# A change to a kernel

A Trainium2 kernel in raw Bass. Each change is traced through the code before it is run; then its result is given, and at the end why.

## The inputs

From the reference program:

~~~python
kernel_name = 'mk_prb_d2_jaxref_r4_0341c4'
~~~

The reference program's inputs, by name, type and shape:

~~~text
L0_attn_hidden_states: float32 [1, 4096, 256]
L0_attn_c_attn_w: float32 [256, 768]
L0_attn_c_attn_b: float32 [768]
L0_attn_c_proj_w: float32 [256, 256]
L0_attn_c_proj_b: float32 [256]
L0_ffn_kernel: bfloat16 [256, 256]
L0_ffn_input_scale: float32 [1]
L0_ffn_kernel_scale: float32 [1]
L0_ffn_bias: bfloat16 [256]
L1_attn_Wqkv: float32 [256, 768]
L1_attn_Wproj: float32 [256, 256]
L1_ffn_n1_w: float32 [256]
L1_ffn_n2_w: float32 [256]
L1_ffn_wq: float32 [256, 256]
L1_ffn_wk: float32 [256, 256]
L1_ffn_wv: float32 [256, 256]
L1_ffn_wo: float32 [256, 256]
L1_ffn_qn_w: float32 [16]
L1_ffn_kn_w: float32 [16]
L1_ffn_gate_w: float32 [4, 256]
L1_ffn_e0_up: float32 [512, 256]
L1_ffn_e0_down: float32 [256, 512]
L1_ffn_e1_w1: float32 [512, 256]
L1_ffn_e1_w2: float32 [512, 256]
L1_ffn_e1_down: float32 [256, 512]
L1_ffn_e2_l1: float32 [512, 256]
L1_ffn_e2_l2: float32 [512, 512]
L1_ffn_e2_l3: float32 [512, 512]
L1_ffn_e2_l4: float32 [256, 512]
L1_ffn_e3_down: float32 [256, 256]
L1_ffn_e3_up: float32 [512, 256]
L1_ffn_e3_out: float32 [256, 512]
~~~

## The kernel

This version passes the check below. Parts that the changes do not touch are left out, as marked.

~~~python
from contextlib import ExitStack
import numpy as np
import concourse.bass as bass
from concourse import mybir
F32 = mybir.dt.float32
BF16 = mybir.dt.bfloat16
F16 = mybir.dt.float16
U32 = mybir.dt.uint32
F32R = mybir.dt.float32r
ALU = mybir.AluOpType
ACT = mybir.ActivationFunctionType
AX = mybir.AxisListType
P = 128
TOKENS, DIM = 4096, 256
HEADS, HEAD_DIM = 16, 16
STRIP = 512
STRIPS = TOKENS // STRIP
BLOCKS = STRIP // P
DC = DIM // P
GROUP = 4
GROUPS = HEADS // GROUP
GCOL = 32
# ... lines 23 to 27 left out
PAIRS = GROUP // 2
SCALE = HEAD_DIM ** -0.5
STRIDE = 8
NSTR = TOKENS // STRIDE
# ... lines 32 to 61 left out
def _build(nc, ctx, d, out):
# ... lines 63 to 74 left out
    v_d = [scratch(f"v_scratch{a}", (GROUPS, TOKENS, GROUP * GCOL)) for a in range(3)]
# ... lines 76 to 100 left out
    with ExitStack() as st1:
# ... lines 102 to 145 left out
        def embed_sp():
# ... lines 147 to 162 left out
            for s in range(STRIPS):
# ... lines 164 to 169 left out
                for g in range(GROUPS):
                    dst = v_d[0][g, s * STRIP:(s + 1) * STRIP, :].rearrange("(b p) n -> p b n", p=P)
                    sp.dma_start(dst, ves[s % 2][:, :, g * GROUP * GCOL:(g + 1) * GROUP * GCOL]).then_inc(v_stored[s % 2], 16)
# ... lines 173 to 178 left out
        def embed_pe():
# ... lines 180 to 190 left out
            for s in range(STRIPS):
                high_low = xt[s % 2]
                pe.wait_ge(xt_split, s + 1)
                for b in range(BLOCKS):
                    tok = slice(b * P, (b + 1) * P)
# ... lines 196 to 281 left out
        def embed_dve():
# ... lines 283 to 351 left out
            for s in range(STRIPS):
                vt = ves[s % 2]
                for half in range(2):
# ... lines 355 to 357 left out
                    for i in range(2):
                        b = 2 * half + i
                        dve.tensor_tensor(
                            vt[:, b, :].rearrange("p (h n) -> p h n", n=GCOL)[:, :, 0:HEAD_DIM],
# ... lines 362 to 400 left out
                m.then_inc(based, 1)
            pool.wait_ge(weights_in, 7 * 16)
            base(0)
            for s in range(STRIPS):
                if s + 1 < STRIPS:
                    base(s + 1)
        embed_sp()
        embed_pe()
        embed_act()
        embed_dve()
        embed_pool()
        stage_end([(gemm8_done, 2 * STRIPS), (y_copied, 2 * STRIPS), (summed, 2 * STRIPS), (part_low_set, 2 * STRIPS), (ones_stored, 16),
                   (v_stored[0], 64 * 4), (v_stored[1], 64 * 4), (parts_stored, 32 * STRIPS),
                   (base_stored[0], 16 * 3), (base_stored[1], 16 * 3), (base_stored[2], 16 * 2)])
    queries_in, ao_stored = [sem(f"queries_in{i}") for i in range(8)], [sem(f"aos_stored{i}") for i in range(2)]
    pv_copied, negated = sem("pv_copied"), sem("negated")
    def attend(jobs, stage, splits, past):
        sparse = jobs == (0,)
        held = 4 if sparse else 7
        groups = [(a, g) for a in jobs for g in range(GROUPS)]
        units = [(a, g, j if n % 2 == 0 else STRIPS - 1 - j) for n, (a, g) in enumerate(groups) for j in range(STRIPS)]
        sizes = [NSTR // P + 1 if sparse else BLOCKS * (j + 1) for _, _, j in units]
        ends = list(np.cumsum(sizes).tolist())
        total = ends[-1]
        def merged(n):
            return not sparse and units[n][2] >= MERGE_FROM
        def tiles_of(n):
            j = units[n][2]
            if sparse:
                return [("strided", 2 * i + odd, b) for i in range(PAIRS) for b in range(BLOCKS) for odd in range(2)] + [
                    ("local", odd, b) for b in range(0, BLOCKS, 2) for odd in range(2)]
            if not merged(n):
                return [(kc, 2 * i + odd, b) for kc in range(j + 1) for i in range(PAIRS) for b in range(BLOCKS) for odd in range(2)]
            merges = [(2 * i + odd, b) for odd in range(2) for i in range(PAIRS) for b in range(BLOCKS)]
            plain = [[(kc, 2 * i + odd, b) for kc in range(2, j + 1) for i in range(PAIRS) for b in range(BLOCKS)] for odd in range(2)]
            quads = sizes[n]
            tiles, begun, ended = [], 0, 0
            for quad in range(quads):
                over = begun
                if begun < len(merges) and quad * len(merges) // (quads - 1) >= begun:
                    h, b = merges[begun]
                    tiles += [plain[1 - h % 2].pop(0), ("minus", h, b)]
                    begun += 1
                else:
                    tiles += [plain[0].pop(0), plain[1].pop(0)]
                if ended < over:
                    h, b = merges[ended]
                    tiles += [("over", h, b), plain[1 - h % 2].pop(0)]
                    ended += 1
                else:
                    tiles += [plain[0].pop(0), plain[1].pop(0)]
            return tiles
        def lead(n):
            if sparse:
                return sizes[0] + 2
            if n >= len(units) - STRIPS:
                return sizes[n] + 4
            return min(max(sizes) + 4, 10 + int((2 * BLOCKS * (ends[n] - sizes[n])) ** 0.5))
        order = []
        ahead = [(n, t) for n in range(len(units)) for t in tiles_of(n)]
        at = 0
        def emit_tiles(goal):
            nonlocal at
            while at < min(goal, len(ahead)):
                n, tile = ahead[at]
                first_tile = at == 0 or ahead[at - 1][0] != n
                if first_tile:
                    order.append(("queries", n + 1, None))
                order.append(("tile", n, tile))
                of_unit = at - 4 * (ends[n] - sizes[n])
                if of_unit == 5 and n >= 1:
                    order.append(("hand", n - 1, None))
                at += 1
                if at == 4 * ends[n]:
                    order.append(("negate", n, None))
                    if n == len(units) - 1:
                        order.append(("hand", n, None))
        for n in range(len(units)):
            emit_tiles(4 * (ends[n] - sizes[n] + lead(n)))
            emit_tiles(4 * ends[n] + 6)
# ... lines 481 to 496 stand in the diff
            if kind in ("tile", "hand", "out"):
                user = kind, n, what
                side_at[user] = len(side_at)
                side_users.append(user)
                if kind == "tile" and what[0] == "minus":
                    minus_at[n, what[1:]] = len(minus_at)
                else:
                    freed_at[user] = len(freed_at)
                if kind == "tile" and what[0] == "over":
                    over_at[n, what[1:]] = len(over_at)
                if kind == "tile" and what[0] in ("strided", units[n][2]):
                    masked_at[n, what] = len(masked_at)
        masked_tiles, over_tiles = list(masked_at), list(over_at)
        assert over_tiles == list(minus_at)
        with ExitStack() as st:
            keys_in, values_in, str_in = ([sem(f"{k}_{stage}_in{i}") for i in range(2)] for k in ("keys", "values", "strided"))
            first_keys_in = sem(f"first_keys_{stage}_in")
            masks_in, bias_set = sem(f"masks_{stage}_in"), sem(f"after_bias_{stage}_set")
            side_filled, side_freed = sem(f"side_filled_{stage}"), sem(f"side_freed_{stage}")
            scored, exp_done, weighed = (sem(f"{k}_{stage}") for k in ("scored", "exp_done", "weighed"))
            split_done = sem(f"split_{stage}")
            compacted = sem("strided_keys_set") if sparse else None
            negkeys_set, exceeded = (None, None) if sparse else (sem("negkeys_set"), sem("exceeded"))
            keys = [sbuf(st, f"keys_{stage}_{i}", [P, PAIRS, TOKENS], F32R) for i in range(2)]
            values = [sbuf(st, f"values_{stage}_{i}", [P, TOKENS // P, GROUP * GCOL]) for i in range(2)]
            queries = [sbuf(st, f"queries_{stage}_{i}", [P, PAIRS, STRIP], F32R) for i in range(held)]
            probs = [sbuf(st, f"probs_{stage}_{i}", [P, 2, STRIP]) for i in range(4)]
            maxes = [sbuf(st, f"maxes_{stage}_{i}", [P, GROUP * BLOCKS, STRIPS]) for i in range(2)]
            neg = sbuf(st, f"neg_{stage}", [P, GROUP * BLOCKS])
            neg_parts = [sbuf(st, f"neg_parts_{stage}_{i}", [P, 2, MROWS, PAIRS, BLOCKS], F32R) for i in range(2)]
            neg_rows = [sbuf(st, f"neg_rows_{stage}_{i}", [MROWS * GROUP * BLOCKS, P], F32R) for i in range(2)]
            outs = [sbuf(st, f"outs_{stage}_{i}", [P, STRIP]) for i in range(2)]
            recips = [sbuf(st, f"recips_{stage}_{i}", [P, BLOCKS, GROUP]) for i in range(2)]
            aos = [sbuf(st, f"aos_{stage}_{i}", [P, BLOCKS, GROUP * HEAD_DIM]) for i in range(2)]
            masks = []
            masked_scores = [sbuf(st, f"masked_scores_{stage}_{i}", [P, STRIP]) for i in range(2)]
            if not sparse:
                negkeys = [sbuf(st, f"negkeys_{i}", [P, PAIRS, STRIP], F32R) for i in range(2)]
                excess = [sbuf(st, f"excess_{i}", [P, STRIP]) for i in range(2)]
                causal_add = sbuf(st, "causal_add", [P, STRIP], BF16)
                eye2 = sbuf(st, "eye2_bf", [P, 2, P], BF16)
                tri_key2 = sbuf(st, "tri_key2", [P, 2, P], BF16)
                halves = [(eye2, "c_ident_bf"), (tri_key2, "c_tri_key")]
            if sparse:
                after_add = sbuf(st, "after_add", [P, 2 * NSTR - P // STRIDE], F16)
                str_keys = [sbuf(st, f"str_keys_{i}", [P, PAIRS, NSTR], F32R) for i in range(2)]
                str_values = [sbuf(st, f"str_values_{i}", [P, NSTR // P, GROUP * GCOL]) for i in range(2)]
                mask_q = sbuf(st, "mask_q", [P, P // STRIDE], F16)
                eye2 = sbuf(st, "eye2_h", [P, 2, P], F16)
                mask_k2 = sbuf(st, "mask_k2", [P, 2, 2 * P * STRIDE - STRIP], F16)
                after_bias = sbuf(st, "after_bias", [P, 1])
                tri0_q2 = sbuf(st, "tri0_q2", [P, 2, P], F16)
                tri0_k2 = sbuf(st, "tri0_k2", [P, 2, P], F16)
                masks = [(mask_q, "c_mask_q")]
                halves = [(eye2, "c_ident_h"), (mask_k2, "c_mask_k"), (tri0_q2, "c_tri0_q"), (tri0_k2, "c_tri0_k")]
            mask_loads = len(masks) + 2 * len(halves) + 4
            def load_keys(queue, group, tokens, loaded):
                a, g = groups[group]
                for odd in range(2):
                    for i, (_, part) in enumerate(TERMS):
                        src = parts_d[a][part][DIM + g * GROUP * HEAD_DIM:DIM + (g + 1) * GROUP * HEAD_DIM, tokens]
                        first_row = odd * HALF + i * HEAD_DIM
                        queue.dma_start(keys[group % 2][first_row:first_row + HEAD_DIM, :, tokens].bitcast(F32),
                                        src.rearrange("(h o e) t -> o e h t", o=2, e=HEAD_DIM)[odd]).then_inc(loaded, 16)
            def load_values(queue, group):
                a, g = groups[group]
                queue.dma_start(values[group % 2][:], v_d[a][g].rearrange("(b p) n -> p b n", p=P)).then_inc(values_in[group % 2], 16)
                if sparse:
                    queue.dma_start(str_values[group % 2][:], v_d[a][g].rearrange("(c p e) n -> p c e n", p=P, e=STRIDE)
                                    [:, :, STRIDE - 1, :]).then_inc(str_in[group % 2], 16)
            def attend_sp():
                def load_queries(n):
                    a, g, j = units[n]
                    if n >= held:
                        sp.wait_ge(weighed, ends[n - held])
                    for odd in range(2):
                        for i, (part, _) in enumerate(TERMS):
                            src = parts_d[a][part][g * GROUP * HEAD_DIM:(g + 1) * GROUP * HEAD_DIM, j * STRIP:(j + 1) * STRIP]
                            first_row = odd * HALF + i * HEAD_DIM
                            sp.dma_start(queries[n % held][first_row:first_row + HEAD_DIM, :, :].bitcast(F32),
# ... lines 577 to 592 left out
                if sparse:
                    load_keys(sp, 0, slice(0, TOKENS), first_keys_in)
                    load_queries(0)
                else:
                    load_keys(sp, 0, slice(0, STRIP), first_keys_in)
                    load_queries(0)
                for kind, n, what in order:
                    if kind == "queries" and n < len(units):
                        load_queries(n)
                    elif kind == "unit" and n < len(splits[2]):
                        load_split(n)
                    elif kind == "hand":
                        sp.wait_ge(side_freed, freed_at[kind, n, what] + 1)
# ... lines 606 to 609 left out
                    elif kind == "out":
                        a, g, j = units[n]
                        sp.wait_ge(side_freed, freed_at[kind, n, what] + 1)
                        cols = slice(g * GROUP * HEAD_DIM, (g + 1) * GROUP * HEAD_DIM)
                        sp.dma_start(rows_of(ao_d[a], j)[:, :, cols], aos[n % 2][:]).then_inc(ao_stored[n % 2], 16)
            def wait_keys(n):
                group = n // STRIPS
                if group == 0:
                    pe.wait_ge(first_keys_in, 96)
                    if not sparse and n >= 1:
                        pe.wait_ge(keys_in[0], 96)
                else:
                    pe.wait_ge(keys_in[group % 2], 96 * (group // 2 + (1 if group % 2 or not sparse else 0)))
            def attend_pe():
                def rows(h, n):
                    return slice(h % 2 * HALF, h % 2 * HALF + n)
                def add_masks(banks, mask, start, stop):
                    for part in range(2):
                        for odd, bank in banks:
                            own = slice(odd * HALF, (odd + 1) * HALF)
# ... lines 630 to 635 left out
                for kind, n, what in order:
                    if kind not in ("tile", "hand", "out", "unit", "score", "weigh"):
                        continue
# ... lines 639 to 641 left out
                    if kind in ("tile", "hand", "out"):
                        e = side_at[kind, n, what]
# ... lines 644 to 647 left out
                                pe.wait_ge(side_freed, freed_at[user] + 1)
                            else:
                                pe.wait_ge(exceeded, minus_at[user[1], user[2][1:]] + 1)
                    if kind == "tile":
                        kc, h, b = what
                        if what == tiles_of(n)[0]:
                            pe.wait_ge(queries_in[n % 8], 128 * ((past + n) // 8) + 96)
                            wait_keys(n)
                            if sparse:
                                pe.wait_ge(compacted, 2 * (n // STRIPS + 1))
                        if kc == "strided":
                            m = pe.matmul(bank, q[rows(h, TROWS), h // 2, b * P:(b + 1) * P], str_keys[n // STRIPS % 2][rows(h, TROWS), h // 2, :],
                                          start=True, stop=True)
                        elif kc == "local":
                            add_masks([(h, bank)], tri0_q2, True, False)
                            for i in range(PAIRS):
                                for block in (b, b + 1):
                                    own, col = j * STRIP + block * P, (2 * i + block - b) * P
                                    m = pe.matmul(bank[:, col:col + P], q[rows(h, TROWS), i, block * P:(block + 1) * P],
                                                  k[rows(h, TROWS), i, own:own + P], start=False, stop=(i == PAIRS - 1 and block > b))
                        elif kc == "minus":
                            if h == 0 and b == 0:
                                pe.wait_ge(negkeys_set, 2 * (n // STRIPS + 1))
                            pe.matmul(bank, q[rows(h, TROWS), h // 2, b * P:(b + 1) * P], k[rows(h, TROWS), h // 2, 0:STRIP],
                                      start=True, stop=False)
                            m = pe.matmul(bank, q[rows(h, TROWS), h // 2, b * P:(b + 1) * P],
                                          negkeys[n // STRIPS % 2][rows(h, TROWS), h // 2, :], start=False, stop=True)
                        elif kc == "over":
                            m = pe.matmul(bank, q[rows(h, TROWS), h // 2, b * P:(b + 1) * P], k[rows(h, TROWS), h // 2, STRIP:2 * STRIP],
                                          start=True, stop=True)
                        else:
                            width = (b + 1) * P if kc == j else STRIP
                            m = pe.matmul(bank[:, 0:width], q[rows(h, TROWS), h // 2, b * P:(b + 1) * P],
                                          k[rows(h, TROWS), h // 2, kc * STRIP:kc * STRIP + width], start=True, stop=True)
                        m.then_inc(side_filled, 1)
                    elif kind == "hand":
                        pe.wait_ge(negated, past + n + 1)
                        pe.transpose(bank[0:MROWS * GROUP * BLOCKS, 0:P], neg_parts[n % 2][:].bitcast(F32).rearrange("p o s h b -> p (o s h b)"),
                                     ident[:]).then_inc(side_filled, 1)
                    elif kind == "out":
                        pe.wait_ge(pv_copied, past + n + 1)
                        for b in range(BLOCKS):
                            m = pe.transpose(bank[:, b * P:(b + 1) * P], outs[n % 2][:, b * P:(b + 1) * P], ident[:])
                        m.then_inc(side_filled, 1)
                    elif kind == "unit":
                        pe.wait_ge(queries_in[n % 8], 128 * ((past + n) // 8 + 1))
                    elif kind == "score":
                        m_at, c, h = what
                        i = 2 * m_at + h // 2
                        at2 = 2 * (i % 2)
                        if h % 2 == 0 and i >= 2:
                            pe.wait_ge(exp_done, i - 1)
                        if h % 2 == 0:
                            continue
                        pair = [psum[:, at2, :], psum[:, at2 + 1, :]]
                        if not sparse:
                            diagonal = c >= BLOCKS * j
                            first_col = max(0, c - BLOCKS * j) * P
                            for odd in range(2):
                                own, full = rows(odd, SROWS), pair[odd]
                                m = pe.matmul(full[:, first_col:STRIP], k[own, h // 2, c * P:(c + 1) * P], q[own, h // 2, first_col:STRIP],
                                              start=True, stop=not diagonal)
                            if diagonal:
                                m = add_masks([(odd, full[:, first_col:first_col + P]) for odd, full in enumerate(pair)], tri_key2, False, True)
                        elif c < NSTR // P:
                            before = j * STRIP - c * P * STRIDE
                            partly = -STRIP < before < P * STRIDE
                            for odd in range(2):
                                own, full = rows(odd, SROWS), pair[odd]
                                m = pe.matmul(full, str_keys[n // STRIPS % 2][own, h // 2, c * P:(c + 1) * P], q[own, h // 2, :],
                                              start=True, stop=not partly)
                            if partly:
                                m = add_masks(list(enumerate(pair)), mask_k2[:, :, before:before + STRIP], False, True)
                        else:
                            add_masks(list(enumerate(pair)), tri0_k2, True, False)
                            for b in range(BLOCKS):
                                at = j * STRIP + b * P
                                for odd, full in enumerate(pair):
                                    own = rows(odd, SROWS)
                                    m = pe.matmul(full[:, b * P:(b + 1) * P], k[own, h // 2, at:at + P], q[own, h // 2, b * P:(b + 1) * P],
# ... lines 728 to 735 stand in the diff
                            if n >= 1:
# ... lines 737 to 755 stand in the diff
                        act.wait_ge(first_keys_in, 96)
                        act.wait_ge(masks_in, 16 * mask_loads)
                    else:
                        act.wait_ge(keys_in[group % 2], 96 * (group // 2 + group % 2))
                    if group >= 2:
                        act.wait_ge(weighed, ends[STRIPS * (group - 1) - 1])
                    for odd in range(2):
                        own = slice(odd * HALF, odd * HALF + SROWS)
                        act.activation(str_keys[group % 2][own, :, :], keys[group % 2][own, :, STRIDE - 1::STRIDE].bitcast(F32),
                                       ACT.Copy).then_inc(compacted, 1)
                if sparse:
                    compact(0)
                    act.wait_ge(bias_set, 1)
                for kind, n, what in order:
                    if kind == "queries":
                        continue
                    a, g, j = units[n]
                    if kind == "unit" and sparse and n % STRIPS == STRIPS - 3 and n // STRIPS + 1 < len(groups):
                        compact(n // STRIPS + 1)
                    elif kind == "tile" and what[0] == "minus":
                        e, i = side_at[kind, n, what], minus_at[n, what[1:]]
                        act.wait_ge(side_filled, e + 1)
                        if i >= 2:
                            last_n, (h, b) = over_tiles[i - 2]
                            act.wait_ge(side_freed, freed_at["tile", last_n, ("over", h, b)] + 1)
                        act.activation(excess[i % 2][:], psum[:, 5 + e % 3, :], ACT.Relu).then_inc(exceeded, 1)
                    elif kind == "score" and what[2] % 2 == 1:
                        m_at, c, h = what
                        first_col = 0 if sparse else max(0, c - BLOCKS * j) * P
                        hidden = sparse and c < NSTR // P and j * STRIP - c * P * STRIDE <= -STRIP
                        extra = {"bias": after_bias[:, 0:1]} if hidden else {}
                        i = 2 * m_at + h // 2
                        at2 = 2 * (i % 2)
                        act.wait_ge(scored, i + 1)
                        if i >= 4 and h == 1:
# ... lines 791 to 797 stand in the diff
                        act.activation(outs[n % 2][:], psum[:, 4, :], ACT.Copy).then_inc(pv_copied, 1)
            def attend_dve():
                if sparse:
                    dve.memset(after_bias[:], NEG0 * SCALE).then_inc(bias_set, 1)
                    chain.then(dve.memset(after_add[:, 0:NSTR - P // STRIDE], 0.0))
                    chain.then(dve.memset(after_add[:, NSTR:], NEG0))
                    dve.wait_ge(masks_in, 16 * mask_loads)
                    chain.then(dve.tensor_copy(after_add[:, NSTR - P // STRIDE:NSTR], mask_q[:]))
                else:
                    chain.then(dve.memset(causal_add[:], 0.0))
                    chain.settle()
                    chain.then(dve.tensor_copy(causal_add[:, STRIP - P:STRIP], tri_query[:]))
                chain.settle()
                for kind, n, what in order:
                    if kind == "tile":
                        kc, h, b = what
                        a, g, j = units[n]
                        e = side_at[kind, n, what]
                        bank, mx = psum[:, 5 + e % 3, :], maxes[n % 2]
                        if kc == "minus":
                            continue
                        dve.wait_ge(side_filled, e + 1)
                        if kc in ("strided", j):
                            width, mask = STRIP, None
                            if kc == "strided":
                                first = (STRIPS * BLOCKS - 1 - BLOCKS * j - b) * P // STRIDE
                                mask = after_add[:, first:first + NSTR]
                            else:
                                width = (b + 1) * P
                                mask = causal_add[:, STRIP - width:STRIP]
                            t = masked_at[n, what]
                            if t >= 2:
                                last_n, last_what = masked_tiles[t - 2]
                                dve.wait_ge(side_freed, freed_at["tile", last_n, last_what] + 1)
                            col = 0 if sparse else kc - merged(n)
                            m = dve.tensor_tensor_reduce(out=masked_scores[t % 2][:, 0:width], in0=bank[:, 0:width], in1=mask, scale=1.0, scalar=-3e38,
                                                         op0=ALU.add, op1=ALU.max, accum_out=mx[:, h * BLOCKS + b, col:col + 1])
                        elif kc == "over":
                            i = over_at[n, (h, b)]
                            dve.wait_ge(exceeded, i + 1)
                            m = dve.tensor_tensor_reduce(out=excess[i % 2][:], in0=bank, in1=excess[i % 2][:], scale=1.0, scalar=-3e38,
                                                         op0=ALU.add, op1=ALU.max, accum_out=mx[:, h * BLOCKS + b, 0:1])
                        elif kc == "local":
                            m = dve.tensor_reduce(mx[:].rearrange("p (h o b) s -> p o h b s", o=2, b=BLOCKS)[:, h, :, b:b + 2, 1],
                                                  bank.rearrange("p (h b n) -> p h b n", h=PAIRS, b=2), AX.X, ALU.max)
                        else:
                            col = kc - merged(n)
                            m = dve.tensor_reduce(mx[:, h * BLOCKS + b, col:col + 1], bank, AX.X, ALU.max)
                        m.then_inc(side_freed, 1)
                    elif kind == "negate":
                        a, g, j = units[n]
                        mx, n3 = maxes[n % 2], neg_parts[n % 2]
                        dve.wait_ge(side_freed, freed_at["tile", n, tiles_of(n)[-1]] + 1)
                        if n >= 2:
                            dve.wait_ge(side_filled, side_at["hand", n - 2, None] + 1)
                        high = n3[:, :, 0].rearrange("p o h b -> p h o b")
                        low = n3[:, :, 1].rearrange("p o h b -> p h o b")
                        negs = neg[:].rearrange("p (h o b) -> p h o b", o=2, b=BLOCKS)
                        chain.then(dve.tensor_reduce(neg[:], mx[:, :, 0:2 if sparse else j + 1 - merged(n)], AX.X, ALU.max, negate=True))
                        chain.settle()
                        chain.then(dve.tensor_copy(high, negs))
                        chain.settle()
                        dve.tensor_tensor(low, negs, high.bitcast(F32), ALU.subtract).then_inc(negated, 1)
                    elif kind == "hand":
                        e = side_at[kind, n, what]
                        dve.wait_ge(side_filled, e + 1)
                        if n >= 2:
                            dve.wait_ge(queries_in[(n - 2) % 8], 128 * ((past + n - 2) // 8 + 1))
                        dve.tensor_copy(neg_rows[n % 2][:], psum[0:MROWS * GROUP * BLOCKS, 5 + e % 3, 0:P]).then_inc(side_freed, 1)
                    elif kind == "out":
                        e = side_at[kind, n, what]
                        bank, r = psum[:, 5 + e % 3, :], recips[n % 2]
                        dve.wait_ge(side_filled, e + 1)
                        turned = bank.rearrange("p (b h n) -> p b h n", b=BLOCKS, n=GCOL)
                        chain.then(dve.reciprocal(r[:], turned[:, :, :, HEAD_DIM]))
                        chain.settle()
                        if n >= 2:
                            dve.wait_ge(ao_stored[n % 2], 16 * ((past + n) // 2))
                        dve.tensor_tensor(aos[n % 2][:].rearrange("p b (h n) -> p b h n", h=GROUP), turned[:, :, :, 0:HEAD_DIM],
                                          r[:].unsqueeze(3).broadcast_to([P, BLOCKS, GROUP, HEAD_DIM]), ALU.mult).then_inc(side_freed, 1)
            def attend_pool():
                tiles, loaded, chunks = splits
                def load(group):
                    if group == 1:
                        pool.wait_ge(weighed, ends[0])
                    else:
                        pool.wait_ge(weighed, ends[STRIPS * (group - 1) - 1])
                    load_keys(pool, group, slice(0, TOKENS), keys_in[group % 2])
                    load_values(pool, group)
                def negate(group):
                    pool.wait_ge(keys_in[group % 2], 96 * (group // 2 + 1))
                    for odd in range(2):
                        own = slice(odd * HALF, odd * HALF + TROWS)
# ... lines 891 to 893 left out
                if not sparse:
                    load_keys(pool, 0, slice(STRIP, TOKENS), keys_in[0])
                load_values(pool, 0)
                if not sparse:
                    negate(0)
                load(1)
                if not sparse:
# ... lines 901 to 908 left out
                for group in range(2, len(groups)):
                    load(group)
                    if not sparse:
# ... lines 912 to 917 left out
            stage_end([(side_freed, len(freed_at)), (side_filled, len(side_at)), (weighed, total), (pv_copied, past + len(units)),
# ... lines 919 to 922 left out
    attend((0,), "sparse", (stage3, [sem(f"stage3_in{i}") for i in range(2)], [
# ... lines 924 to 926 left out
    with middle_early, ExitStack() as st3:
# ... lines 928 to 968 left out
        parts_order.append((STRIPS - 1, 2))
# ... lines 970 to 983 left out
        for s in range(STRIPS):
            if s + 1 < STRIPS:
                root_order += [("ln", s + 1), ("rms", s + 1)]
            if s >= 1:
                root_order.append(("heads", s - 1))
        root_order.append(("heads", STRIPS - 1))
        root_at = {who: i for i, who in enumerate(root_order)}
        def middle_sp():
# ... lines 992 to 1004 left out
            def store_v(s, a):
                sp.wait_ge(v_copied, 8 * s + 4 * a)
                for g in range(GROUPS):
                    dst = v_d[a][g, s * STRIP:(s + 1) * STRIP, :].rearrange("(b p) n -> p b n", p=P)
                    sp.dma_start(dst, ves[a - 1][:, :, g * GROUP * GCOL:(g + 1) * GROUP * GCOL]).then_inc(v_stored[a - 1], 16)
# ... lines 1010 to 1034 left out
        def middle_pe():
            def wait_pair(kind, n, half):
                at = pair_at[kind, n, half]
                if at >= 2:
# ... lines 1039 to 1041 left out
                    elif user == "x":
# ... lines 1043 to 1070 left out
            def project(s, a, weight):
                xt = xts[a - 1]
                pe.wait_ge(x_split, 2 * s + a)
                for b in range(BLOCKS):
                    tok = slice(b * P, (b + 1) * P)
# ... lines 1076 to 1195 left out
        def middle_dve():
# ... lines 1197 to 1277 left out
            def make_lows(s, a):
# ... lines 1279 to 1282 left out
                for half in range(2):
                    dve.wait_ge(part_high_set, 2 * k + half + 1)
                    fs = slice(2 * half, 2 * half + 2)
# ... lines 1286 to 1366 left out
    with ExitStack() as st5:
# ... lines 1368 to 1394 left out
        for name, n_in, n_out, first_col in (
                ("e0_down", HID, DIM, MASKED), ("e2_l2", HID, HID, 0), ("e1_down", HID, DIM, MASKED), ("e3_down", DIM, DIM, 0),
                ("e2_l3", HID, HID, 0), ("e3_up", DIM, HID, 0), ("e2_l4", HID, DIM, MASKED), ("e3_out", HID, DIM, MASKED)):
            late_chunks += matrix(st5, name, d["L1_ffn_" + name], n_in, n_out, first_col)
# ... lines 1399 to 1404 left out
        for name, _, _, n_out, _, gate in layers:
            first_h.append(first_h[-1] + n_out * (2 if gate else 1))
            first_g.append(first_g[-1] + n_out)
# ... lines 1408 to 1412 left out
        for s in range(STRIPS):
# ... lines 1414 to 1417 left out
            if s + 1 < STRIPS:
                o_order.append(("router", s + 1, 0))
# ... lines 1420 to 1451 left out
        def experts_pe():
# ... lines 1453 to 1489 left out
            def hidden(s, layer):
# ... lines 1491 to 1496 left out
                for f in range(n_out):
                    for which, weight in enumerate((name, gate) if gate else (name,)):
                        u = per_h * s + first_h[layer] + (2 * f + which if gate else f)
                        if u >= 4:
# ... lines 1501 to 1504 left out
                            elif 0 <= gate_u < 2 * HC:
# ... lines 1506 to 1756 left out
def shape_constants(bf16):
# ... lines 1758 to 1769 left out
    return {
# ... lines 1771 to 1776 left out
        "c_tri0_q": np.tile(key_after.T * NEG0, (1, GROUP)).astype(np.float16),
        "c_mask_q": ((STRIDE * own + STRIDE - 1 > part) * NEG0).astype(np.float16),
        "c_mask_k": ((STRIDE * part + STRIDE - 1 > ahead) * NEG0).astype(np.float16),
        "c_ones": np.ones((MROWS, GROUP, TOKENS), dtype=bf16),
# ... lines 1781 to 1804 left out
~~~

## The check

Each version is built for the chip and then run in the instruction-level simulator with its race detector on. The run must end, and the outputs must be finite and agree with the reference within bounds. A version can fail by a data race, a semaphore race, a deadlock, NaN or inf, wrong values, a read of memory that it has not written, or a refusal by the build. The simulator fills memory that was never written with NaN and refuses most reads of bytes that still belong to an earlier tile. The race detector takes semaphore waits and drains, with what follows from them, as order. Queue order serves between TensorE's matmuls and transposes, except in the row-tile case below; on another engine it does not order a compute instruction's write after an earlier compute instruction's read, whatever the distance. It also counts as data races, when nothing orders them, two engines on one PSUM bank and 32-partition quadrant, reads included; two matmuls from different row tiles of one tiling mode into one bank and quadrant; and two Pool instructions in which different Q7 cores both read or both write the same 16 partitions, the cores being counted from each operand's start partition. A wait on an engine's compute instruction covers its earlier compute instructions. Most reads of SBUF or PSUM bytes last written under another tensor's name are refused, padding included.

## Change 1, to the kernel above

~~~diff
--- before.py
+++ after.py
@@ -481,16 +481,16 @@
             order.append(("unit", n, None))
             for c in range(sizes[n]):
                 m = ends[n] - sizes[n] + c
-                emit_tiles(4 * (m + lead(n)) + 2)
-                for h in range(GROUP):
-                    order.append(("score", n, (m, c, h)))
-                    if n >= 1 and c == 1 and h == 3:
+                for half in range(2):
+                    order.append(("score", n, (m, c, 2 * half)))
+                    order.append(("score", n, (m, c, 2 * half + 1)))
+                    if n >= 1 and c == 1 and half == 1:
                         order.append(("out", n - 1, None))
-                    if h % 2 == 1:
-                        emit_tiles(4 * (m + lead(n)) + (2, 4)[h // 2])
-                if c >= 1:
-                    order.append(("weigh", n, (m - 1, c - 1)))
-            order.append(("weigh", n, (m, c)))
+                    emit_tiles(4 * (m + lead(n)) + 2 * half + 2)
+                    if c >= 1:
+                        order.append(("weigh", n, (m - 1, c - 1, half)))
+            order.append(("weigh", n, (m, c, 0)))
+            order.append(("weigh", n, (m, c, 1)))
         order.append(("out", len(units) - 1, None))
         side_at, side_users, freed_at, minus_at, over_at, masked_at = {}, [], {}, {}, {}, {}
         for kind, n, what in order:
@@ -728,8 +728,8 @@
                                                   start=False, stop=(b == BLOCKS - 1))
                         m.then_inc(scored, 1)
                     else:
-                        m_at, c = what
-                        if c == 0:
+                        m_at, c, half = what
+                        if c == 0 and half == 0:
                             pe.wait_ge(values_in[n // STRIPS % 2], 16 * (n // STRIPS // 2 + 1))
                             if sparse:
                                 pe.wait_ge(str_in[n // STRIPS % 2], 16 * (n // STRIPS // 2 + 1))
@@ -737,19 +737,24 @@
                                 pe.wait_ge(pv_copied, past + n)
                         pe.wait_ge(exp_done, 2 * m_at + 2)
                         local = sparse and c == NSTR // P
-                        for b in (range(BLOCKS) if local else (None,)):
+                        first_col = max(half * STRIP // 2, 0 if sparse else (c - BLOCKS * j) * P)
+                        last_col = (half + 1) * STRIP // 2
+                        if first_col >= last_col:
+                            continue
+                        for b in (range(first_col // P, last_col // P) if local else (None,)):
                             for h in range(GROUP):
                                 own_rows = slice(h * GCOL, (h + 1) * GCOL)
                                 if local:
                                     cols, vt = slice(b * P, (b + 1) * P), v[:, BLOCKS * j + b, own_rows]
                                 elif sparse:
-                                    cols, vt = slice(0, STRIP), str_values[n // STRIPS % 2][:, c, own_rows]
+                                    cols, vt = slice(first_col, last_col), str_values[n // STRIPS % 2][:, c, own_rows]
                                 else:
-                                    cols, vt = slice(max(0, c - BLOCKS * j) * P, STRIP), v[:, c, own_rows]
+                                    cols, vt = slice(first_col, last_col), v[:, c, own_rows]
                                 m = pe.matmul(psum[own_rows, 4, cols], vt, probs[(2 * m_at + h // 2) % 4][:, h % 2, cols],
                                               start=(c == 0), stop=(c == sizes[n] - 1 and b in (None, BLOCKS - 1)),
                                               skip_group_check=True)
-                        m.then_inc(weighed, 1)
+                        if half == 1:
+                            m.then_inc(weighed, 1)
             def attend_act():
                 def compact(group):
                     if group == 0:
@@ -791,7 +796,7 @@
                             act.wait_ge(weighed, m_at - 1)
                         act.activation(probs[i % 4][:, :, first_col:STRIP], psum[:, at2:at2 + 2, first_col:STRIP],
                                        ACT.Exp, scale=SCALE, **extra).then_inc(exp_done, 1)
-                    elif kind == "weigh" and what[0] == ends[n] - 1:
+                    elif kind == "weigh" and what[0] == ends[n] - 1 and what[2] == 1:
                         act.wait_ge(weighed, ends[n])
                         if n >= 2:
                             act.wait_ge(side_filled, side_at["out", n - 2, None] + 1)
~~~

### Trace

1. The diff, hunk by hunk.
- Order builder: `emit_tiles` before the scores is dropped. Each chunk now yields two score pairs, each followed by tiles and a half `weigh`. The `weigh` entries become `(m, c, half)`, and `out` of unit n-1 goes at `c == 1 and half == 1`.
- PE `weigh` head: unpacks `half`, and guards the values/str/pv waits with `c == 0 and half == 0`.
- PE `weigh` body: PSUM bank 4 and `probs` are accessed in columns 0:256 or 256:512. There is a `continue` for an empty half, and `weighed` is incremented only at `half == 1`.
- ACT: the copy of bank 4 to `outs` happens at the last `weigh` with `what[2] == 1`.

2. Tile emission. The old goals per chunk were 4(m+lead)+2, then +2 again after h=1 (no effect), then +4. The new goals are 2*half+2, so +2 after the first pair and +4 after the second. The totals per chunk are unchanged, and two tiles move behind the first pair. Could the hand of unit n come after the scores of n? Before any `unit` entry, `emit_tiles(4 * ends[n] + 6)` runs, and the hand of n is appended at tile index 5 of unit n+1, or at the end for the last unit. It still precedes every score of n. Closed.

3. Is `weighed` counted correctly? The increment is in `half == 1`, behind the `continue`. For half 1, `first_col = max(256, (c - 4j) * 128)` and `last_col = 512`. The largest c - 4j is 3, giving 384 < 512, so half 1 is never skipped. For half 0 with c - 4j = 2, first_col is 256 and last_col is 256, so it is skipped, and 3 likewise. Those columns are causally hidden, so skipping them is right. One increment per chunk gives `ends[n]` after unit n, which is what ACT, SP and Pool wait for. The Trainium skill's TensorE page says matmuls complete in program order, so the half 1 increment also covers the half 0 matmuls. The `probs` slots are released only after both halves have read them.

4. Could the earlier half 0 `weigh` form a cycle? For chunk m, PE issues score pair 2m, then `weigh(m-1, half 0)`, which waits `exp_done` >= 2(m-1)+2 = 2m, meaning exps 0..2m-1. Exp 2m-2 waits `weighed` >= m-2, meaning chunks 0..m-3, and chunk m-3's half 1 was issued in the iteration of chunk m-2. With m=4: PE waits for 8 exps, exp 6 waits for `weighed` >= 2, and chunks 0 and 1 were weighed during iterations 1 and 2. Everything waited for stands earlier in `order`. At the end of a unit, both halves follow the last pair. No cycle arises.

5. The `out` position. For n >= 1 the order at c=1 is: score pair 0, `weigh(c=0, half 0)`, score pair 1, `out n-1`, `weigh(c=0, half 1)`. Could half 0 overwrite bank 4 before ACT has copied it? At `c == 0 and half == 0` the code reaches `if n >= 1:` and `pe.wait_ge(pv_copied, past + n)`, so the copy of n-1 is complete. `pv_copied` for n-1 waits for `weighed` >= ends[n-1] and for `out n-3` to be filled, both earlier in the order. The ordering holds for the write.

6. Operands. Half 0 matmuls write `psum[own_rows, 4, 0:256]` and half 1 matmuls write `psum[own_rows, 4, 256:512]`, with own_rows 0:32, 32:64, 64:96 and 96:128, one quadrant per h. For the local chunk, b runs over range(0, 2) and range(2, 4). All moving operands are contiguous slices of `probs`. No bounds problem appears, and `skip_group_check=True` was already on the call, so the group check offers no objection.

7. Accumulation flags: `start=(c == 0)`. Previously each head issued a single c=0 matmul covering 0:512 in its quadrant. Does a second start within the same bank and quadrant disturb the first half? The Trainium skill's PSUM page says `first_mm` clears the written bits, not the data, over the whole 2 KiB bank on the quadrants written, whichever columns are named. Take head 0, quadrant 0, bank 4, in a dense unit with j=1 (8 chunks):
- c=0, half 0: start=True, bits of 0:512 cleared, 0:256 written, bits 0:256 set.
- c=0, half 1: start=True, bits of 0:512 cleared again, 256:512 written, bits 256:512 set. The data in 0:256 stays but its bits are now clear.
- c=1, half 0: start=False, the bits of 0:256 are clear, so it overwrites instead of adding. The c=0 partial sum is gone, and the bits are set.
- c=1, half 1: the bits are set, so it adds correctly.
- c=2 onward: both halves add, except that half 0 is skipped at c=6 and c=7.
Half 1 is right; half 0 is short by the contribution of keys 0..127.

8. Could the order rescue it by finishing half 0's group before half 1 starts? No: `for half in range(2)` puts both c=0 halves inside iteration c=1, and c=1's half 0 follows in iteration 2. The two groups are interleaved in every unit.

9. Extent. For j=0: c=1 half 0 writes 128:256 only, so columns 0:128 keep c=0, while queries 128..255 lose keys 0..127 and see only their own block. For j >= 1, queries 0..255 of each strip lose the first 128 keys. In the sparse stage, strided chunk 0 is lost for columns 0:256 in strips that see it. All heads are hit, in both stages.

10. Are the results finite? The denominator is column HEAD_DIM of the same accumulation, read by `dve.reciprocal(r[:], turned[:, :, :, HEAD_DIM])`. It loses the same chunk, so each row is normalised over the remaining keys. The diagonal or local chunk is still added, so a visible key remains. The memory is written and finite, so neither NaN nor an unwritten read follows. The attention averages are simply over the wrong key set.

11. Remaining places. ACT's copy follows `weighed` >= ends[n], and the next unit's first `weigh` waits for `pv_copied`, so no PE write of bank 4 is concurrent with it. Other users of the `weigh` tuple on ACT use indices 0 and 2. The lines around 639 are partly unseen and do not change the start flags.

12. Weighing. Semaphores, order and shapes close. The second `start=True` in each bank 4 quadrant drops chunk 0 from the first half of every strip, on every schedule, as TensorE order is fixed. Dropping 128 keys out of at most 256 for early tokens, and strided keys in the sparse stage, should exceed the bounds. The forecast is finite wrong values.

Verdict before the run: it gives wrong values (chance of passing: 4 in 100).

### Result

The version produced NaN or inf.

~~~text
NonfiniteError: recips_dense_0 has 640 nonfinite elements, 1.953125%
~~~

## Trying a fix

Step 7 found the fault: `start=(c == 0)` at half 1. `recips_dense_0` holds reciprocals of bank 4's denominators, so its 640 nonfinite elements fit zeros left by the lost chunk, likely underflowed remaining weights. Each quadrant needs one start per unit, at half 0, which chunk 0 never skips.

~~~diff
--- before.py
+++ after.py
@@ -752,5 +752,5 @@
                                     cols, vt = slice(first_col, last_col), v[:, c, own_rows]
                                 m = pe.matmul(psum[own_rows, 4, cols], vt, probs[(2 * m_at + h // 2) % 4][:, h % 2, cols],
-                                              start=(c == 0), stop=(c == sizes[n] - 1 and b in (None, BLOCKS - 1)),
+                                              start=(c == 0 and half == 0), stop=(c == sizes[n] - 1 and b in (None, BLOCKS - 1)),
                                               skip_group_check=True)
                         if half == 1:
~~~

The half 0 start clears each head's bank and quadrant once. Half 1 of chunk 0 then finds clear bits in columns 256:512 and overwrites, while later chunks add in both halves. Chunk 0 has first_col 0 in every unit, so the start always runs. Semaphore counts and order stay as they were. The remaining risk is a second fault in the new order that the nonfinite values hid; the sums themselves should match the original. Chance of passing: 92 in 100.

The patched version passed the check.

The run confirms that one start per unit and quadrant removes the nonfinite values and keeps the outputs within bounds; the patched version was not run on a chip. It does not show the underflow itself. The 640 are elements of a read through `broadcast_to([P, BLOCKS, GROUP, HEAD_DIM])`, 16 per reciprocal, so 40 reciprocals. The patch cures the fault, adds no wait and keeps the split into halves.

## Why change 1 failed

The rule comes from the Trainium skill's PSUM page: a matmul with `first_mm` clears the written bits of the whole 2 KiB bank in the quadrants it writes, and a later matmul without it overwrites where a bit is clear. Before the change, one full-width c=0 matmul per head protected each quadrant.

A chip would be harmed too: the page measured this loss on trn2, with no error raised. This kernel on a chip is not run.

The trace in hindsight. Steps 7 to 9 reached the cause, and their arithmetic holds. Step 10 went wrong: "a visible key remains" was taken to mean a nonzero denominator, and "neither NaN nor an unwritten read follows" was concluded from it.

The printed code argues against that. `negate` reduces `mx[:, :, 0:2 if sparse else j + 1 - merged(n)]`, so the subtracted maximum still counts the dropped keys. A full softmax sum contains the term of its own maximum, near 1. A sum that lost that term has no such lower bound, and fp32 `ACT.Exp` can return 0 for the rest. `dve.reciprocal` of that sum stands directly in the path, before any output comparison.

How large the score gaps are depends on the inputs, so the printed lines show the risk of inf, not its certainty. Step 12 ranked only wrong values and left this out. Its "drops chunk 0 from the first half of every strip" is also too wide: as step 9 found, columns 0:128 of a dense j=0 unit keep chunk 0.

To carry over. When an accumulation is split by columns within one PSUM bank and quadrant, look for a `start=True` matmul issued there while another column group still has matmuls to add: it clears that group's bits too, even if each group has only one start. If a softmax denominator loses a chunk that its subtracted maximum still counts, test whether the sum can reach 0 before forecasting finite values.
